# A change to a kernel

A Trainium2 kernel in raw Bass. Each change is traced through the code before it is run; then its result is given, and at the end why.

## The inputs

From the reference program:

~~~python
kernel_name = 'mk_prb_d1_jaxref_r8_9901a1'
~~~

The reference program's inputs, by name, type and shape:

~~~text
L0_attn_x: float32 [2, 512, 256]
L0_attn_Wq: float32 [256, 256]
L0_attn_Wk: float32 [256, 64]
L0_attn_Wv: float32 [256, 64]
L0_attn_Wo: float32 [256, 256]
L0_ffn_SU_ug: float32 [256]
L0_ffn_SU_dp: float32 [1024]
L0_ffn_Wscale_ug: float32 [2048]
L0_ffn_Wscale_dp: float32 [256]
L0_ffn_W_up: float32 [1024, 256]
L0_ffn_W_gate: float32 [1024, 256]
L0_ffn_W_down: float32 [256, 1024]
~~~

## The kernel

This version passes the check below. Parts that the changes do not touch are left out, as marked.

~~~python
from contextlib import ExitStack
import concourse.bass as bass
from concourse import mybir
ALU = mybir.AluOpType
ACT = mybir.ActivationFunctionType
AX = mybir.AxisListType
F32 = mybir.dt.float32
F32R = mybir.dt.float32r
BF16 = mybir.dt.bfloat16
P = 128
B, S, E = 2, 512, 256
TOK = B * S
NH, NKV = 16, 4
D = E // NH
R = NH // NKV
F = 1024
KE = E // P
KF = F // P
C = S // P
T = TOK // P
NG = B * NKV
# ... lines 22 to 24 left out
Q_PART = (0, 0, 0, 1, 1, 2)
K_PART = (0, 1, 2, 0, 1, 0)
# ... lines 27 to 46 stand in the diff
            return c.enter_context(nc.sbuf_tensor(name, shape, dt))
        def sem(name):
            return ctx.enter_context(nc.semaphore(name))
        q_stack = sb("q_stack", [P, B * NH, S], BF16)
        k_stack = sb("k_stack", [P, NG, S], BF16)
        v_ones = sb("v_ones", [P, B, C, NKV, 32], F32)
        cst_sb = sb("cst_sb", [P, 3, P], F32)
        ident = cst_sb[:, 0, :]
# ... lines 55 to 62 left out
        s_up = sb("s_up", [P, KF], F32)
        s_dp = sb("s_dp", [P, KE], F32)
        half = sb("half", [P, C], F32)
        stats = sb("stats", [P, T, 6], F32)
        mv = sb("mv", [P, T, 2], F32)
        var_eps = sb("var_eps", [P, T], F32)
        rstd = sb("rstd", [P, T], F32)
        rowmax = sb("rowmax", [P, NG, C, R], F32)
# ... lines 71 to 77 stand in the diff
            xh = sb("xh", [P, KE, TOK // 2], F32R, c)
            xl = sb("xl", [P, KE, TOK // 2], F32R, c)
            xh1 = sb("xh1", [P, KE, TOK // 2], F32R, c)
            xl1 = sb("xl1", [P, KE, TOK // 2], F32R, c)
# ... lines 82 to 89 stand in the diff
            vT = sb("vT", [P, B, S], F32, c)
            wqkv_sb = sb("wqkv_sb", [P, KE, 3 * P], F32, c)
            wqkv_h = sb("wqkv_h", [P, KE, 3 * P], F32R, c)
# ... lines 93 to 95 left out
            wgu_l = sb("wgu_l", [P, KE, 2 * F], F32R, c)
            fh = sb("fh", [P, KE, TOK], F32R, c)
            fl = sb("fl", [P, KE, TOK], F32R, c)
            silu = sb("silu", [P, 2, S], F32, c)
# ... lines 100 to 112 stand in the diff
        ld_wgu = [sem(f"ld_wgu{i}") for i in range(GU_RING)]
        ld_wo, ld_xT = sem("ld_wo"), sem("ld_xT")
# ... lines 115 to 121 stand in the diff
        filled = sem("filled")
        stat_done = sem("stat_done")
        rstd_done = sem("rstd_done")
        norm_done = sem("norm_done")
        xT_done = sem("xT_done")
        xh_done, xl_done = sem("xh_done"), sem("xl_done")
        wqkv_hi, wqkv_lo = sem("wqkv_hi"), sem("wqkv_lo")
        wgu_hi, wgu_lo = sem("wgu_hi"), sem("wgu_lo")
        tile_done = sem("tile_done")
        tile_first = sem("tile_first")
        tile_rest = sem("tile_rest")
        part_m, part_l = sem("part_m"), sem("part_l")
        vT_done = sem("vT_done")
        v_turned = sem("v_turned")
        v_ready = sem("v_ready")
        s_done = sem("s_done")
        max_done = sem("max_done")
        negmax_done = sem("negmax_done")
        negmaxT_done = sem("negmaxT_done")
# ... lines 141 to 147 stand in the diff
        pv_done = sem("pv_done")
        oT_out = sem("oT_out")
        o_turned = sem("o_turned")
        recip_done, o_done = sem("recip_done"), sem("o_done")
        down_done = sem("down_done")
        acc_done = sem("acc_done")
        wo_hi, wo_lo = sem("wo_hi"), sem("wo_lo")
        ot_done = sem("ot_done")
        oh_done, ol_done = sem("oh_done"), sem("ol_done")
        attn_done = sem("attn_done")
        y_done = sem("y_done")
        block = ctx.enter_context(nc.Block())
        def toks(b):
            return slice(b * S, (b + 1) * S)
        @block.sync
        def _(sp):
# ... lines 164 to 171 stand in the diff
                    sp.wait_ge(wgu_hi, n - GU_RING + 1)
                    sp.wait_ge(wgu_lo, n - GU_RING + 1)
                sp.dma_start(wgu_sb[:, n % GU_RING, :, :],
# ... lines 175 to 181 stand in the diff
                sp.wait_ge(part_m, j + 1)
                sp.wait_ge(part_l, j + 1)
                rows = slice(0, 64 if what == "kv" else P)
                sp.dma_start(parts_dram[j, rows], part[rows, j, :, :]).then_inc(st_parts[j], 16)
            def load_stack(j):
                b, what = TILES[STACKED[j]]
# ... lines 188 to 211 left out
            for g in range(NG):
                sp.wait_ge(negmaxT_done, g + 1)
                for p in range(2):
                    sp.dma_start(q_stack[MAX_ROW + p:MAX_ROW + p + 1, g * R:(g + 1) * R, :],
                                 negmaxT[p * R:(p + 1) * R, g % 2, :]).then_inc(st_max[g], 16)
            sp.wait_ge(h_done, len(FFN))
            sp.dma_start(acc[:, :, :], xT.rearrange("(k p) n -> p k n", p=P)).then_inc(ld_xT, 16)
            sp.dma_start(wo_sb[:, :, :], wo.rearrange("(k p) n -> p k n", p=P)).then_inc(ld_wo, 16)
# ... lines 220 to 235 stand in the diff
                                   ALU.pow).then_inc(rstd_done, 1)
                if b == 0:
                    pool.wait_ge(wqkv_hi, 1)
                    pool.wait_ge(ld_wqkv, 16)
                    pool.tensor_tensor(wqkv_l[:, :, :], wqkv_sb[:, :, :], wqkv_h[:, :, :].bitcast(F32),
                                       ALU.subtract).then_inc(wqkv_lo, 1)
            def gate_up_lo(n):
# ... lines 243 to 245 left out
                pool.tensor_tensor(wgu_l[:, :, cols], wgu_sb[:, n % GU_RING, :, :],
                                   wgu_h[:, :, cols].bitcast(F32), ALU.subtract).then_inc(wgu_lo, 1)
            def hadamard_stage(s):
                src, dst = (wd_b, wd_a) if s % 2 else (wd_a, wd_b)
# ... lines 250 to 262 stand in the diff
            hadamard_stage(1)
# ... lines 264 to 269 stand in the diff
                u = probs[:, g % 2, k, :]
                if k < 2:
# ... lines 272 to 276 left out
                    v, pattern = u.rearrange("p (h q) -> p h q", h=4)[:, :, 0:P], [[0, 4], [1, P]]
                pool.affine_select(out=v, in_=v, pattern=pattern, compare_op=ALU.is_ge, fill=0.0, base=0,
# ... lines 279 to 284 stand in the diff
            act.copy(ident_bf[:, :], ident).then_inc(consts_cast, 1)
            act.copy(mask_bf[:, :], cst_sb[:, 2, :]).then_inc(consts_cast, 1)
            def gate_up_hi(n):
                act.wait_ge(ld_wgu[n % GU_RING], 16 * (n // GU_RING + 1))
                act.copy(wgu_h[:, :, n * 2 * P:(n + 1) * 2 * P],
# ... lines 290 to 300 stand in the diff
                j = STACKED.index(i)
                if what == "kv":
                    act.copy(vT[64:P, b, :], ps[64:P, :]).then_inc(vT_done, 1)
                    act.copy(part[0:64, j, 0, :], ps[0:64, :]).then_inc(tile_first, 1)
                else:
                    act.copy(part[:, j, 0, :], ps).then_inc(tile_first, 1)
            def mid_part(i):
                if TILES[i][1][0] == "f":
                    return
                j = STACKED.index(i)
# ... lines 311 to 353 stand in the diff
                for t in range(b * C, (b + 1) * C):
                    dve.wait_ge(ld_x[t // 2], 16)
                    ins = dve.bn_stats(stats[:, t, :], x_sb[:, t, :])
                ins.then_inc(stat_done, 1)
                dve.wait_ge(stat_done, 3 * b + 1)
                for t in range(b * C, (b + 1) * C):
                    ins = dve.bn_aggr(mv[:, t, :], stats[:, t, :])
                ins.then_inc(stat_done, 1)
                dve.wait_ge(stat_done, 3 * b + 2)
                dve.tensor_scalar(var_eps[:, b * C:(b + 1) * C], mv[:, b * C:(b + 1) * C, 1], EPS, None,
                                  ALU.add).then_inc(stat_done, 1)
            def normalise(b):
                dve.wait_ge(rstd_done, b + 1)
                for t in range(b * C, (b + 1) * C):
                    dve.tensor_scalar(x_sb[:, t, :], x_sb[:, t, :], mv[:, t, 0:1], rstd[:, t:t + 1],
# ... lines 369 to 380 stand in the diff
                                      ALU.subtract).then_inc(tile_rest, 1)
                    return
                j = STACKED.index(i)
                rows = slice(0, 64 if what == "kv" else P)
                if j >= 2:
                    dve.wait_ge(part_l, j - 1)
                dve.tensor_tensor(rest[rows, j % 2, :], ps[rows, :], part[rows, j, 0, :],
                                  ALU.subtract).then_inc(tile_rest, 1)
            def low_part(i):
                if TILES[i][1][0] == "f":
                    return
                j = STACKED.index(i)
                rows = slice(0, 64 if TILES[i][1] == "kv" else P)
                dve.wait_ge(part_m, j + 1)
                dve.tensor_tensor(part[rows, j, 2, :], rest[rows, j % 2, :], part[rows, j, 1, :],
                                  ALU.subtract).then_inc(part_l, 1)
            def v_out(b):
# ... lines 398 to 404 stand in the diff
            dve.wait_ge(ld_vec, 16)
            for k in range(KE):
                for m in range(KE):
                    dve.tensor_scalar(had[:, k, m * P:(m + 1) * P], cst_sb[:, 1, :], su_ug[:, k:k + 1],
                                      -1.0 if k and m else 1.0, ALU.mult, ALU.mult).then_inc(had_ready, 1)
# ... lines 410 to 412 left out
            x_lo(0, 1)
            normalise(1)
            dve.tensor_scalar(s_gate[:, :], s_gate_raw, 1.0 / 16, None, ALU.mult).then_inc(scales_ready, 1)
# ... lines 416 to 432 stand in the diff
                dve.wait_ge(s_done, i + 1)
                u = bank[:, 2 * (i % 2):2 * (i % 2) + 2, :]
# ... lines 435 to 452 left out
            def negated_max(g):
                dve.wait_ge(max_done, NS * (g + 1))
                dve.tensor_scalar(negmax[:, g, :, 0, :], rowmax[:, g, :, :], -1.0, None,
                                  ALU.mult).then_inc(negmax_done, 1)
                dve.wait_ge(negmax_done, 2 * g + 1)
# ... lines 458 to 471 stand in the diff
                    if k == 2 and 2 * g + AHEAD < len(FFN):
                        gated(2 * g + AHEAD)
                negated_max(g)
                if 2 * g + AHEAD + 1 < len(FFN):
# ... lines 476 to 537 stand in the diff
                    for c in range(C):
# ... lines 539 to 590 stand in the diff
                    pe.wait_ge(wgu_lo, n + 1)
                    if u >= 2:
# ... lines 593 to 606 stand in the diff
                    ins = pe.transpose(out.bitcast(BF16)[0:2 * R, c * P:(c + 1) * P],
                                       negmax[:, g, c, :, :].rearrange("p a r -> p (a r)"), ident_bf[:, :])
                return ins
            def scores(g, k):
                b, kv = divmod(g, NKV)
                i = g * NS + k
                c, heads = S_UNITS[k]
                n = P * (c + 1)
                if i >= 2:
                    pe.wait_ge(max_done, i - 1)
                if k == 0:
                    pe.wait_ge(ld_stack[3 * b], 16 * TERMS)
                    pe.wait_ge(ld_stack[3 * b + 1 + kv // 2], 16 * TERMS)
                if k == MT_UNIT and g:
                    turn_max(g - 1, bank[:, 2 * (i % 2) + 1, :])
                u = bank[:, 2 * (i % 2):2 * (i % 2) + 2, :].rearrange("p u n -> p (u n)")
                for a, r in enumerate(heads):
                    at = a * (n if c < 2 else S)
                    pe.matmul(u[:, at:at + n], q_stack[0:MAX_ROW, g * R + r, c * P:(c + 1) * P],
                              k_stack[0:MAX_ROW, g, 0:n], start=True, stop=False)
# ... lines 627 to 659 stand in the diff
                    blocks = [(2 * (k - 2) + a, j, a * S + at) for a in range(2) for j, at in ((3, 0), (1, P))]
                else:
                    blocks = [(a, 2, a * 2 * P) for a in range(R)]
                for r, j, at in blocks:
                    ins = pe.matmul(u[:, at:at + S - j * P], k_stack[0:STACK, g, j * P:(j + 1) * P],
                                    q_stack[0:STACK, g * R + r, j * P:S], start=True, stop=True)
                ins.then_inc(t_done, 1)
# ... lines 667 to 740 stand in the diff
    import concourse.bacc as bacc
# ... lines 742 to 748 left out
    hadamard = np.array([[1.0]], np.float32)
    while hadamard.shape[0] < P:
        hadamard = np.block([[hadamard, hadamard], [hadamard, -hadamard]])
# ... lines 752 to 765 left out
    ins = [nc.dram_tensor(f"in_{name}", a.shape, mybir.dt.from_np(a.dtype), kind="ExternalInput").ap()
           for name, a in arrays.items()]
# ... lines 768 to 772 left out
~~~

## The check

Each version is built for the chip and then run in the instruction-level simulator with its race detector on. The run must end, and the outputs must be finite and agree with the reference within bounds. A version can fail by a data race, a semaphore race, a deadlock, NaN or inf, wrong values, a read of memory that it has not written, or a refusal by the build. The simulator fills memory that was never written with NaN and refuses most reads of bytes that still belong to an earlier tile.

## Change 1, to the kernel above

~~~diff
--- before.py
+++ after.py
@@ -27,20 +27,36 @@
 TERMS = len(Q_PART)
 MAX_ROW = TERMS * D
 STACK = MAX_ROW + 2
+PV_ORDER = (0, 1, 3, 2)
 TILES = [(b, what) for b in range(B) for what in ("kv", "q0", "q1", "f0", "f1")]
+TILE_BANK = (4, 5, 6, 7, 1, 0, 1, 2, 3, 0)
 STACKED = [i for i, (b, what) in enumerate(TILES) if what[0] != "f"]
-TRANSFORMED = [i for i, (b, what) in enumerate(TILES) if what[0] == "f"]
+TURN_BANK = ((0, 1), (2, 3))
+V_BANK = (0, 1)
+HAD_BANK = (2, 3, 6, 7)
+OPENING = [("T", 0), ("H", 0), (0,), (1,), ("T", 1), (2,), ("V", 0), (3,), (4,), ("F", 0), (5,), (6,),
+           ("F", 1), (7,), (8,), ("F", 2), (9,), ("V", 1), ("F", 3)]
+AHEAD = sum(step[0] == "F" for step in OPENING)
 S_UNITS = [(3, (0, 1)), (3, (2, 3)), (0, (0, 1, 2, 3)), (1, (0, 1, 2, 3)), (2, (0, 1)), (2, (2, 3))]
 NS = len(S_UNITS)
 MT_UNIT = 2
 NT = 5
 FFN = [(b, n) for b in range(B) for n in range(KF)]
-AHEAD = 2
+EARLY = 2
+H_RING = 4
+SLOTS = (NG - EARLY) * NT
+PAUSE = 3 * KF
 GU_RING = 4
-def psum_tile(i):
-    return 4 + i % 4
 def ffn_bank(u):
-    return 6 - 2 * (u % 2)
+    return 4 + 2 * (u % 2)
+def t_bank(i):
+    return 4 + 2 * (i % 2)
+def split_after(slot):
+    if slot % 3 == 0 and 0 < slot < PAUSE:
+        return slot // 3 + H_RING - 1
+    return {PAUSE + 1: KF + H_RING - 1, PAUSE + 4: KF + H_RING}.get(slot)
+def last_split():
+    return max(split_after(s) or 0 for s in range(SLOTS))
 def block_kernel(nc, x, xT, wqkv, wgu, wd, wo, vec, cst, yT, parts_dram):
     with ExitStack() as ctx:
         def sb(name, shape, dt, c=ctx):
@@ -71,7 +87,6 @@
         negmax = sb("negmax", [P, NG, C, 2, R], BF16)
         negmaxT = sb("negmaxT", [2 * R, 2, S], BF16)
         recip = sb("recip", [P, C, R], F32)
-        wd_a = sb("wd_a", [P, KF, E], F32)
         wd_b = sb("wd_b", [P, KF, E], F32)
         h_sb = [sb("h_b0", [P, KF, S], F32), None]
         with ExitStack() as c:
@@ -82,8 +97,11 @@
         xh, xl = [xh, xh1], [xl, xl1]
         h_sb[1] = sb("h_b1", [P, KF, S], F32)
         with ExitStack() as c:
+            wd_a = sb("wd_a", [P, KF, E], F32, c)
+        w2_h = sb("w2_h", [P, KF, E], F32R)
+        with ExitStack() as c:
             x_sb = sb("x_sb", [P, T, E], F32, c)
-        w2 = sb("w2", [P, KF, E], F32)
+        w2_l = sb("w2_l", [P, KF, E], F32R)
         with ExitStack() as c:
             part = sb("part", [P, len(STACKED), 3, S], BF16, c)
             rest = sb("rest", [P, 2, S], F32, c)
@@ -100,13 +118,16 @@
         probs = sb("probs", [P, 2, NT, 2 * S], F32)
         acc = sb("acc", [P, KE, TOK], F32)
         o_sb = sb("o_sb", [P, T, E], F32)
-        oT_sb = sb("oT_sb", [P, 2, S], F32)
+        with ExitStack() as c:
+            oT_sb = sb("oT_sb", [P, 2, S], F32, c)
+        out_sb = sb("out_sb", [P, 2, S], F32)
+        h_hi = sb("h_hi", [P, H_RING, S], F32R)
+        h_lo = sb("h_lo", [P, H_RING, S], F32R)
         oh = sb("oh", [P, KE, TOK], F32R)
         ol = sb("ol", [P, KE, TOK], F32R)
         wo_sb = sb("wo_sb", [P, KE, E], F32)
         wo_h = sb("wo_h", [P, KE, E], F32R)
         wo_l = sb("wo_l", [P, KE, E], F32R)
-        out_sb = sb("out_sb", [P, B * KE, S], F32)
         bank = ctx.enter_context(nc.psum_tensor("bank", [P, 8, S], F32))
         ld_x = [sem(f"ld_x{i}") for i in range(4)]
         ld_cst, ld_vec, ld_wqkv, ld_wd = sem("ld_cst"), sem("ld_vec"), sem("ld_wqkv"), sem("ld_wd")
@@ -115,7 +136,7 @@
         st_parts = [sem(f"st_parts{j}") for j in range(len(STACKED))]
         ld_stack = [sem(f"ld_stack{j}") for j in range(len(STACKED))]
         st_max = [sem(f"st_max{g}") for g in range(NG)]
-        st_y = sem("st_y")
+        st_y = [sem(f"st_y{i}") for i in range(B * KE)]
         consts_cast = sem("consts_cast")
         scales_ready = sem("scales_ready")
         had_ready = sem("had_ready")
@@ -141,7 +162,10 @@
         gate_done, up_done = sem("gate_done"), sem("up_done")
         silu_done, h_done = sem("silu_done"), sem("h_done")
         stage_done = sem("stage_done")
-        w2_made, w2_ready = sem("w2_made"), sem("w2_ready")
+        had_made, had_out = sem("had_made"), sem("had_out")
+        w2_hi, w2_lo = sem("w2_hi"), sem("w2_lo")
+        h_hi_done, h_lo_done = sem("h_hi_done"), sem("h_lo_done")
+        h_used = sem("h_used")
         t_done = sem("t_done")
         exp_done = sem("exp_done")
         probs_masked = sem("probs_masked")
@@ -164,8 +188,9 @@
             x_t = x.rearrange("(t p) e -> p t e", p=P)
             for i in range(4):
                 sp.dma_start(x_sb[:, 2 * i:2 * i + 2, :], x_t[:, 2 * i:2 * i + 2, :]).then_inc(ld_x[i], 16)
+            sp.dma_start(wqkv_sb[:, :, :], wqkv.rearrange("(k p) n -> p k n", p=P)).then_inc(ld_wqkv, 16)
+            sp.dma_start(wd_b[:, :, :], wd.rearrange("(k p) n -> p k n", p=P)).then_inc(ld_wd, 16)
             sp.dma_start(vec_sb[:, :], vec).then_inc(ld_vec, 16)
-            sp.dma_start(wqkv_sb[:, :, :], wqkv.rearrange("(k p) n -> p k n", p=P)).then_inc(ld_wqkv, 16)
             wgu_t = wgu.rearrange("(k p) n -> p k n", p=P)
             def load_gate_up(n):
                 if n >= GU_RING:
@@ -175,7 +200,6 @@
                              wgu_t[:, :, n * 2 * P:(n + 1) * 2 * P]).then_inc(ld_wgu[n % GU_RING], 16)
             for n in range(GU_RING):
                 load_gate_up(n)
-            sp.dma_start(wd_a[:, :, :], wd.rearrange("(k p) n -> p k n", p=P)).then_inc(ld_wd, 16)
             def store_stack(j):
                 b, what = TILES[STACKED[j]]
                 sp.wait_ge(tile_first, STACKED[j] + 1)
@@ -220,16 +244,15 @@
             for i in range(B * KE):
                 sp.wait_ge(y_done, i + 1)
                 b, m = divmod(i, KE)
-                sp.dma_start(yT[m * P:(m + 1) * P, toks(b)], out_sb[:, i, :]).then_inc(st_y, 16)
-            sp.wait_ge(st_y, 16 * B * KE)
+                sp.dma_start(yT[m * P:(m + 1) * P, toks(b)], out_sb[:, i % 2, :]).then_inc(st_y[i], 16)
+            for i in range(B * KE):
+                sp.wait_ge(st_y[i], 16)
         @block.gpsimd
         def _(pool):
-            pool.dma_start(cst_sb[:, :, :], cst.rearrange("(c p) n -> p c n", p=P)).then_inc(ld_cst, 16)
             pool.memset(half[:, :], -0.5).then_inc(filled, 1)
+            pool.wait_ge(filled, 1)
             pool.memset(v_ones[:, :, :, :, :], 1.0).then_inc(filled, 1)
             pool.wait_ge(filled, 2)
-            pool.memset(k_stack[MAX_ROW:MAX_ROW + 2, :, :], 1.0).then_inc(filled, 1)
-            pool.wait_ge(filled, 3)
             for b in range(B):
                 pool.wait_ge(stat_done, 3 * (b + 1))
                 pool.tensor_tensor(rstd[:, b * C:(b + 1) * C], var_eps[:, b * C:(b + 1) * C], half[:, :],
@@ -250,13 +273,14 @@
                 if s:
                     pool.wait_ge(stage_done, 2 * s)
                 else:
-                    pool.wait_ge(ld_wd, 16)
+                    pool.wait_ge(had_out, 4)
                 a = src[:, :, :].rearrange("p (u two w) n -> p two u (w n)", two=2, w=1 << s)
                 o = dst[:, :, :].rearrange("p (u two w) n -> p two u (w n)", two=2, w=1 << s)
                 pool.tensor_tensor(o[:, 0], a[:, 0], a[:, 1], ALU.add).then_inc(stage_done, 1)
                 pool.tensor_tensor(o[:, 1], a[:, 0], a[:, 1], ALU.subtract).then_inc(stage_done, 1)
             for n in range(4):
                 gate_up_lo(n)
+            pool.memset(k_stack[MAX_ROW:MAX_ROW + 2, :, :], 1.0).then_inc(filled, 1)
             hadamard_stage(0)
             gate_up_lo(4)
             gate_up_lo(5)
@@ -264,6 +288,9 @@
             gate_up_lo(6)
             gate_up_lo(7)
             hadamard_stage(2)
+            pool.wait_ge(w2_hi, 1)
+            pool.tensor_tensor(w2_l[:, :, :], wd_b[:, :, :], w2_h[:, :, :].bitcast(F32),
+                               ALU.subtract).then_inc(w2_lo, 1)
             for i in range(NG * NT):
                 g, k = divmod(i, NT)
                 pool.wait_ge(exp_done, i + 1)
@@ -279,6 +306,7 @@
                                    channel_multiplier=-1).then_inc(probs_masked, 1)
         @block.scalar
         def _(act):
+            act.dma_start(cst_sb[:, :, :], cst.rearrange("(c p) n -> p c n", p=P)).then_inc(ld_cst, 16)
             act.wait_ge(ld_wqkv, 16)
             act.copy(wqkv_h[:, :, :], wqkv_sb[:, :, :]).then_inc(wqkv_hi, 1)
             act.wait_ge(ld_cst, 16)
@@ -290,11 +318,11 @@
                          wgu_sb[:, n % GU_RING, :, :]).then_inc(wgu_hi, 1)
             def x_hi(b, k):
                 act.wait_ge(xT_done, KE * b + k + 1)
-                act.copy(xh[b][:, k, :], bank[:, KE * b + k, :]).then_inc(xh_done, 1)
+                act.copy(xh[b][:, k, :], bank[:, TURN_BANK[b][k], :]).then_inc(xh_done, 1)
             def tile_hi(i):
                 b, what = TILES[i]
                 act.wait_ge(tile_done, i + 1)
-                ps = bank[:, psum_tile(i), :]
+                ps = bank[:, TILE_BANK[i], :]
                 if what[0] == "f":
                     act.copy(fh[:, int(what[1]), toks(b)], ps).then_inc(tile_first, 1)
                     return
@@ -311,43 +339,71 @@
                 rows = slice(0, 64 if TILES[i][1] == "kv" else P)
                 act.wait_ge(tile_rest, i + 1)
                 act.copy(part[rows, j, 1, :], rest[rows, j % 2, :]).then_inc(part_m, 1)
-            x_hi(0, 0)
-            x_hi(0, 1)
-            gate_up_hi(0)
-            x_hi(1, 0)
-            x_hi(1, 1)
-            for i in range(len(TILES)):
-                tile_hi(i)
-                if i:
-                    mid_part(i - 1)
-                if i in (3, 4, 8):
-                    gate_up_hi({3: 1, 4: 2, 8: 3}[i])
-            mid_part(len(TILES) - 1)
-            act.wait_ge(scales_ready, 3)
-            for u, (b, n) in enumerate(FFN):
-                if 4 + u < KF:
-                    gate_up_hi(4 + u)
+            def gate(u):
+                b, n = FFN[u]
+                act.wait_ge(scales_ready, 3)
                 act.wait_ge(gate_done, u + 1)
                 if u >= 2:
                     act.wait_ge(h_done, u - 1)
                 act.activation(silu[:, u % 2, :], bank[:, ffn_bank(u), :], ACT.Silu,
                                scale=s_gate[:, n:n + 1]).then_inc(silu_done, 1)
+            last = None
+            for kind, *at in OPENING:
+                if kind == "T":
+                    x_hi(at[0], 0)
+                    x_hi(at[0], 1)
+                    gate_up_hi(at[0])
+                elif kind == "H":
+                    for q in range(4):
+                        act.wait_ge(had_made, q + 1)
+                        act.copy(wd_a[:, 2 * q:2 * q + 2, :],
+                                 bank[:, HAD_BANK[q], :].rearrange("p (k n) -> p k n", k=2)).then_inc(had_out, 1)
+                elif kind == "F":
+                    gate(at[0])
+                elif kind != "V":
+                    tile_hi(kind)
+                    if last is not None:
+                        mid_part(last)
+                    last = kind
+                    if kind in (4, 6):
+                        gate_up_hi({4: 2, 6: 3}[kind])
+            for u in range(AHEAD, len(FFN)):
+                if u < KF:
+                    gate_up_hi(u)
+                gate(u)
+                if u == len(FFN) - 4:
+                    act.wait_ge(stage_done, 6)
+                    act.copy(w2_h[:, :, :], wd_b[:, :, :]).then_inc(w2_hi, 1)
             def exps(i):
                 g, k = divmod(i, NT)
                 act.wait_ge(t_done, i + 1)
                 if g >= 2:
-                    act.wait_ge(pv_done, g - 1)
-                act.activation(probs[:, g % 2, k, :], bank[:, 2 * (i % 2):2 * (i % 2) + 2, :], ACT.Exp,
+                    act.wait_ge(pv_done, C * (g - 2) + (1, 1, 3, 3, 4)[k])
+                act.activation(probs[:, g % 2, k, :], bank[:, t_bank(i):t_bank(i) + 2, :], ACT.Exp,
                                scale=SCALE).then_inc(exp_done, 1)
+            def split_h(i):
+                b, n = divmod(i, KF)
+                if i >= H_RING:
+                    act.wait_ge(h_used, i - H_RING + 1)
+                else:
+                    act.wait_ge(h_done, len(FFN))
+                act.copy(h_hi[:, i % H_RING, :], h_sb[b][:, n, :]).then_inc(h_hi_done, 1)
             for i in range(NG * NT):
                 exps(i)
-                if i == 4:
+                slot = i - EARLY * NT
+                if i in (1, 3, 5, 7):
+                    split_h(i // 2)
+                if i == 8:
                     act.wait_ge(ld_wo, 16)
                     act.copy(wo_h[:, :, :], wo_sb[:, :, :]).then_inc(wo_hi, 1)
+                if slot >= 0 and split_after(slot) is not None:
+                    split_h(split_after(slot))
+            for i in range(last_split() + 1, B * KF):
+                split_h(i)
             for i in range(B * KE):
                 b, k = divmod(i, KE)
                 act.wait_ge(ot_done, i + 1)
-                act.copy(oh[:, k, toks(b)], bank[:, k, :]).then_inc(oh_done, 1)
+                act.copy(oh[:, k, toks(b)], bank[:, 4 + i, :]).then_inc(oh_done, 1)
         @block.vector
         def _(dve):
             def statistics(b):
@@ -369,12 +425,12 @@
                                       ALU.subtract, ALU.mult).then_inc(norm_done, 1)
             def x_lo(b, k):
                 dve.wait_ge(xh_done, KE * b + k + 1)
-                dve.tensor_tensor(xl[b][:, k, :], bank[:, KE * b + k, :], xh[b][:, k, :].bitcast(F32),
+                dve.tensor_tensor(xl[b][:, k, :], bank[:, TURN_BANK[b][k], :], xh[b][:, k, :].bitcast(F32),
                                   ALU.subtract).then_inc(xl_done, 1)
             def tile_lo(i):
                 b, what = TILES[i]
                 dve.wait_ge(tile_first, i + 1)
-                ps = bank[:, psum_tile(i), :]
+                ps = bank[:, TILE_BANK[i], :]
                 if what[0] == "f":
                     m = int(what[1])
                     dve.tensor_tensor(fl[:, m, toks(b)], ps, fh[:, m, toks(b)].bitcast(F32),
@@ -398,7 +454,7 @@
                 dve.wait_ge(v_turned, b + 1)
                 dve.wait_ge(filled, 2)
                 dve.tensor_copy(v_ones[:, b, :, :, 0:D],
-                                bank[:, 2 * b, 0:E].rearrange("p (c g d) -> p c g d", c=C, g=NKV)
+                                bank[:, V_BANK[b], 0:E].rearrange("p (c g d) -> p c g d", c=C, g=NKV)
                                 ).then_inc(v_ready, 1)
             statistics(0)
             dve.wait_ge(ld_cst, 16)
@@ -416,17 +472,26 @@
             dve.scalar_tensor_tensor(s_up[:, :], s_up_raw, 1.0 / 16, su_dp, ALU.mult,
                                      ALU.mult).then_inc(scales_ready, 1)
             dve.tensor_scalar(s_dp[:, :], s_dp_raw, 1.0 / 32, None, ALU.mult).then_inc(scales_ready, 1)
-            x_lo(1, 0)
-            x_lo(1, 1)
-            for i in range(len(TILES)):
-                tile_lo(i)
-                if i:
-                    low_part(i - 1)
-                if i == 3:
-                    v_out(0)
-                if i == 8:
-                    v_out(1)
-            dve.wait_ge(scales_ready, 3)
+            def gated(u):
+                b, n = FFN[u]
+                dve.wait_ge(up_done, u + 1)
+                dve.wait_ge(silu_done, u + 1)
+                dve.scalar_tensor_tensor(h_sb[b][:, n, :], bank[:, ffn_bank(u) + 1, :], s_up[:, n:n + 1],
+                                         silu[:, u % 2, :], ALU.mult, ALU.mult).then_inc(h_done, 1)
+            last = None
+            for kind, *at in OPENING[2:]:
+                if kind == "T":
+                    x_lo(1, 0)
+                    x_lo(1, 1)
+                elif kind == "V":
+                    v_out(at[0])
+                elif kind == "F":
+                    gated(at[0])
+                elif kind != "H":
+                    tile_lo(kind)
+                    if last is not None:
+                        low_part(last)
+                    last = kind
             def unit_max(g, k):
                 i = g * NS + k
                 c, heads = S_UNITS[k]
@@ -458,14 +523,6 @@
                 dve.scalar_tensor_tensor(negmax[:, g, :, 1, :], rowmax[:, g, :, :], -1.0,
                                          negmax[:, g, :, 0, :], ALU.mult, ALU.subtract
                                          ).then_inc(negmax_done, 1)
-            def gated(u):
-                b, n = FFN[u]
-                dve.wait_ge(up_done, u + 1)
-                dve.wait_ge(silu_done, u + 1)
-                dve.scalar_tensor_tensor(h_sb[b][:, n, :], bank[:, ffn_bank(u) + 1, :], s_up[:, n:n + 1],
-                                         silu[:, u % 2, :], ALU.mult, ALU.mult).then_inc(h_done, 1)
-            for u in range(AHEAD):
-                gated(u)
             for g in range(NG):
                 for k in range(NS):
                     unit_max(g, k)
@@ -476,62 +533,83 @@
                     gated(2 * g + AHEAD + 1)
             dve.wait_ge(s_done, NG * NS + 1)
             turned_max(NG - 1, bank[:, 1, :])
-            for q in range(4):
-                dve.wait_ge(w2_made, q + 1)
-                dve.tensor_copy(w2[:, 2 * q:2 * q + 2, :],
-                                bank[:, 4 + q, :].rearrange("p (k n) -> p k n", k=2)).then_inc(w2_ready, 1)
             def oT(g):
-                dve.wait_ge(pv_done, g + 1)
-                dve.tensor_copy(oT_sb[:, g % 2, :], bank[:, 4 + g % 2, :]).then_inc(oT_out, 1)
+                dve.wait_ge(pv_done, C * (g + 1))
+                dve.tensor_copy(oT_sb[:, g % 2, :], bank[:, 0, :]).then_inc(oT_out, 1)
             def normalised(g):
                 b, kv = divmod(g, NKV)
                 dve.wait_ge(o_turned, g + 1)
-                v = bank[:, 6, :].rearrange("p (c r w) -> p c r w", c=C, r=R)
+                v = bank[:, 1, :].rearrange("p (c r w) -> p c r w", c=C, r=R)
                 dve.reciprocal(recip[:, :, :], v[:, :, :, D]).then_inc(recip_done, 1)
                 dve.wait_ge(recip_done, g + 1)
                 o = o_sb[:, b * C:(b + 1) * C, kv * R * D:(kv + 1) * R * D]
                 dve.tensor_tensor(o.rearrange("p c (r d) -> p c r d", r=R), v[:, :, :, 0:D],
                                   recip[:, :, :].unsqueeze(3).to_broadcast([P, C, R, D]),
                                   ALU.mult).then_inc(o_done, 1)
-            def add_ffn(d):
-                b, m = divmod(d, KE)
-                dve.wait_ge(down_done, d + 1)
+            def split_h(i):
+                b, n = divmod(i, KF)
+                dve.wait_ge(h_hi_done, i + 1)
+                dve.tensor_tensor(h_lo[:, i % H_RING, :], h_sb[b][:, n, :],
+                                  h_hi[:, i % H_RING, :].bitcast(F32), ALU.subtract).then_inc(h_lo_done, 1)
+            def add_ffn(b):
+                dve.wait_ge(down_done, b + 1)
                 dve.wait_ge(ld_xT, 16)
-                dve.scalar_tensor_tensor(acc[:, m, toks(b)], bank[:, 7, :], s_dp[:, m:m + 1],
-                                         acc[:, m, toks(b)], ALU.mult, ALU.add).then_inc(acc_done, 1)
+                for m in range(KE):
+                    dve.scalar_tensor_tensor(acc[:, m, toks(b)], bank[:, 2 + m, :], s_dp[:, m:m + 1],
+                                             acc[:, m, toks(b)], ALU.mult, ALU.add).then_inc(acc_done, 1)
+            def turned_lo(i):
+                b, k = divmod(i, KE)
+                dve.wait_ge(oh_done, i + 1)
+                dve.tensor_tensor(ol[:, k, toks(b)], bank[:, 4 + i, :], oh[:, k, toks(b)].bitcast(F32),
+                                  ALU.subtract).then_inc(ol_done, 1)
+            def result(i):
+                b, m = divmod(i, KE)
+                dve.wait_ge(attn_done, i + 1)
+                dve.wait_ge(acc_done, i + 1)
+                if i >= 2:
+                    dve.wait_ge(st_y[i - 2], 16)
+                dve.tensor_tensor(out_sb[:, i % 2, :], bank[:, 4 + i, :], acc[:, m, toks(b)],
+                                  ALU.add).then_inc(y_done, 1)
+            for i in range(H_RING):
+                split_h(i)
             dve.wait_ge(wo_hi, 1)
             dve.tensor_tensor(wo_l[:, :, :], wo_sb[:, :, :], wo_h[:, :, :].bitcast(F32),
                               ALU.subtract).then_inc(wo_lo, 1)
-            for p in range(1, NG):
-                if p >= 2:
-                    normalised(p - 2)
-                if p in (2, 5):
-                    add_ffn(p // 3)
-                oT(p - 1)
-            add_ffn(2)
+            for slot in range(SLOTS):
+                g, k = divmod(slot + EARLY * NT, NT)
+                if k == 1 and g >= 3:
+                    normalised(g - 3)
+                if split_after(slot) is not None:
+                    split_h(split_after(slot))
+                if slot == PAUSE:
+                    add_ffn(0)
+                if k == 4:
+                    oT(g - 2)
+            normalised(NG - 3)
+            oT(NG - 2)
+            split_h(last_split() + 1)
             normalised(NG - 2)
             oT(NG - 1)
+            split_h(last_split() + 2)
+            turned_lo(0)
+            turned_lo(1)
             normalised(NG - 1)
-            add_ffn(3)
-            for b in range(B):
-                for k in range(KE):
-                    dve.wait_ge(oh_done, KE * b + k + 1)
-                    dve.tensor_tensor(ol[:, k, toks(b)], bank[:, k, :], oh[:, k, toks(b)].bitcast(F32),
-                                      ALU.subtract).then_inc(ol_done, 1)
+            for i in range(last_split() + 3, B * KF):
+                split_h(i)
+            turned_lo(2)
+            turned_lo(3)
+            add_ffn(1)
             for i in range(B * KE):
-                b, m = divmod(i, KE)
-                dve.wait_ge(attn_done, i + 1)
-                dve.wait_ge(acc_done, i + 1)
-                dve.tensor_tensor(out_sb[:, i, :], bank[:, 2 + i % 2, :], acc[:, m, toks(b)],
-                                  ALU.add).then_inc(y_done, 1)
+                result(i)
         @block.tensor
         def _(pe):
             def three_passes(out, wh, wl, vh, vl):
                 n = len(wh)
                 for k in range(n):
                     pe.matmul(out, wh[k], vh[k], start=k == 0, stop=False)
-                    pe.matmul(out, wh[k], vl[k], start=False, stop=False)
-                    ins = pe.matmul(out, wl[k], vh[k], start=False, stop=k == n - 1)
+                    pe.matmul(out, wl[k], vh[k], start=False, stop=False)
+                for k in range(n):
+                    ins = pe.matmul(out, wh[k], vl[k], start=False, stop=k == n - 1)
                 return ins
             def turn_x(b):
                 for k in range(KE):
@@ -539,52 +617,43 @@
                         t = b * C + c
                         if k == 0:
                             pe.wait_ge(norm_done, t + 1)
-                        ins = pe.transpose(bank[:, KE * b + k, c * P:(c + 1) * P],
+                        ins = pe.transpose(bank[:, TURN_BANK[b][k], c * P:(c + 1) * P],
                                            x_sb[:, t, k * P:(k + 1) * P], ident)
                     ins.then_inc(xT_done, 1)
             def projection(i):
                 b, what = TILES[i]
-                if i >= 4:
-                    pe.wait_ge(tile_first, i - 3)
-                    pe.wait_ge(tile_rest, i - 3)
-                    if TILES[i - 4][1] == "kv":
-                        pe.wait_ge(vT_done, TILES[i - 4][0] + 1)
+                if i in (2, 3):
+                    pe.wait_ge(had_out, i + 1)
+                elif i == 5:
+                    pe.wait_ge(v_ready, 1)
+                elif i == 6:
+                    pe.wait_ge(tile_rest, 5)
+                elif i == 7:
+                    pe.wait_ge(xl_done, 2 * KE)
+                elif i == 9:
+                    pe.wait_ge(vT_done, 2)
+                    pe.wait_ge(tile_rest, 6)
                 ks = range(KE)
                 if what[0] == "f":
                     m = slice(int(what[1]) * P, (int(what[1]) + 1) * P)
-                    out = bank[:, psum_tile(i), :]
+                    out = bank[:, TILE_BANK[i], :]
                     for k in ks:
                         pe.matmul(out, had[:, k, m], xh[b][:, k, :], start=k == 0, stop=False)
                         ins = pe.matmul(out, had[:, k, m], xl[b][:, k, :], start=False, stop=k == KE - 1)
                 else:
                     m = {"q0": 0, "q1": 1, "kv": 2}[what]
                     m = slice(m * P, (m + 1) * P)
-                    ins = three_passes(bank[:, psum_tile(i), :], [wqkv_h[:, k, m] for k in ks],
+                    ins = three_passes(bank[:, TILE_BANK[i], :], [wqkv_h[:, k, m] for k in ks],
                                        [wqkv_l[:, k, m] for k in ks], [xh[b][:, k, :] for k in ks],
                                        [xl[b][:, k, :] for k in ks])
                 ins.then_inc(tile_done, 1)
             def turn_v(b):
                 pe.wait_ge(vT_done, b + 1)
+                pe.wait_ge(*((tile_rest, 7) if b else (xl_done, KE)))
                 for c in range(C):
-                    ins = pe.transpose(bank[:, 2 * b, c * 64:(c + 1) * 64],
+                    ins = pe.transpose(bank[:, V_BANK[b], c * 64:(c + 1) * 64],
                                        vT[64:P, b, c * P:(c + 1) * P], ident[64:P, 64:P])
                 ins.then_inc(v_turned, 1)
-            pe.wait_ge(ld_cst, 16)
-            turn_x(0)
-            pe.wait_ge(wqkv_lo, 1)
-            pe.wait_ge(xl_done, KE)
-            for i in range(0, 3):
-                projection(i)
-            turn_x(1)
-            turn_v(0)
-            pe.wait_ge(had_ready, KE * KE)
-            for i in range(3, 5):
-                projection(i)
-            pe.wait_ge(xl_done, 2 * KE)
-            for i in range(5, 10):
-                projection(i)
-                if i == 6:
-                    turn_v(1)
             def gate_or_up(u, which):
                 b, n = FFN[u]
                 if which == 0:
@@ -593,14 +662,22 @@
                         pe.wait_ge(silu_done, u - 1)
                 elif u >= 2:
                     pe.wait_ge(h_done, u - 1)
-                if u < 2:
-                    pe.wait_ge(tile_rest, 7 + 2 * u + which)
+                else:
+                    pe.wait_ge(tile_rest, 2 * u + which + 1)
+                    pe.wait_ge(vT_done, 1)
                 m = slice((2 * n + which) * P, (2 * n + which + 1) * P)
                 ks = range(KE)
                 ins = three_passes(bank[:, ffn_bank(u) + which, :], [wgu_h[:, k, m] for k in ks],
                                    [wgu_l[:, k, m] for k in ks], [fh[:, k, toks(b)] for k in ks],
                                    [fl[:, k, toks(b)] for k in ks])
                 ins.then_inc(up_done if which else gate_done, 1)
+            def hadamard():
+                pe.wait_ge(ld_wd, 16)
+                for q in range(4):
+                    for j in (2 * q, 2 * q + 1):
+                        ins = pe.matmul(bank[:, HAD_BANK[q], (j % 2) * E:(j % 2 + 1) * E], cst_sb[:, 1, :],
+                                        wd_b[:, j, :], start=True, stop=True)
+                    ins.then_inc(had_made, 1)
             def turn_max(g, out):
                 pe.wait_ge(negmax_done, 2 * (g + 1))
                 for c in range(C):
@@ -627,33 +704,16 @@
                     ins = pe.matmul(u[:, at + n - P:at + n], ident_bf[:, :], mask_bf[:, :],
                                     start=False, stop=True)
                 ins.then_inc(s_done, 1)
-            pe.wait_ge(consts_cast, 2)
-            for u in range(AHEAD):
-                gate_or_up(u, 0)
-                gate_or_up(u, 1)
-            pe.wait_ge(v_ready, 2)
-            for g in range(NG):
-                for k in range(NS):
-                    scores(g, k)
-                    u = 2 * g + AHEAD + k // 3
-                    if u < len(FFN) and k in (1, 2, 3, 5):
-                        gate_or_up(u, k in (2, 5))
-            pe.wait_ge(max_done, NG * NS)
-            turn_max(NG - 1, bank[:, 1, :]).then_inc(s_done, 1)
-            pe.wait_ge(stage_done, 6)
-            pe.wait_ge(h_done, len(FFN))
-            for q in range(4):
-                for j in (2 * q, 2 * q + 1):
-                    ins = pe.matmul(bank[:, 4 + q, (j % 2) * E:(j % 2 + 1) * E], cst_sb[:, 1, :],
-                                    wd_b[:, j, :], start=True, stop=True)
-                ins.then_inc(w2_made, 1)
             def transposed_scores(g, k):
                 i = g * NT + k
                 if i >= 2:
                     pe.wait_ge(exp_done, i - 1)
+                else:
+                    pe.wait_ge(h_done, len(FFN))
                 if k == 0:
                     pe.wait_ge(st_max[g], 32)
-                u = bank[:, 2 * (i % 2):2 * (i % 2) + 2, :].rearrange("p u n -> p (u n)")
+                    pe.wait_ge(filled, 3)
+                u = bank[:, t_bank(i):t_bank(i) + 2, :].rearrange("p u n -> p (u n)")
                 if k < 2:
                     blocks = [(2 * k + a, 0, a * S) for a in range(2)]
                 elif k < 4:
@@ -667,74 +727,123 @@
             def weighted_values(g, j):
                 b, kv = divmod(g, NKV)
                 pe.wait_ge(probs_masked, g * NT + {0: 2, 1: 4, 3: 4, 2: 5}[j])
-                if j == 0 and g >= 2:
-                    pe.wait_ge(oT_out, g - 1)
+                if j == 0 and g:
+                    pe.wait_ge(oT_out, g)
                 for r in range(R):
                     unit, at = {0: (r // 2, r % 2 * S), 1: (2 + r // 2, r % 2 * S + P),
                                 3: (2 + r // 2, r % 2 * S), 2: (4, r * 2 * P)}[j]
-                    ins = pe.matmul(bank[32 * r:32 * (r + 1), 4 + g % 2, j * P:S], v_ones[:, b, j, kv, :],
+                    ins = pe.matmul(bank[32 * r:32 * (r + 1), 0, j * P:S], v_ones[:, b, j, kv, :],
                                     probs[:, g % 2, unit, at:at + S - j * P], start=j == 0, stop=j == 2,
                                     skip_group_check=True)
-                if j == 2:
-                    ins.then_inc(pv_done, 1)
+                ins.then_inc(pv_done, 1)
             def turn_o(g):
                 pe.wait_ge(oT_out, g + 1)
                 if g:
                     pe.wait_ge(o_done, g)
                 for c in range(C):
-                    ins = pe.transpose(bank[:, 6, c * P:(c + 1) * P], oT_sb[:, g % 2, c * P:(c + 1) * P], ident)
+                    ins = pe.transpose(bank[:, 1, c * P:(c + 1) * P], oT_sb[:, g % 2, c * P:(c + 1) * P], ident)
                 ins.then_inc(o_turned, 1)
             def down():
-                for d in range(B * KE):
-                    b, m = divmod(d, KE)
+                for b in range(B):
+                    if b:
+                        pe.wait_ge(acc_done, KE * b)
                     for n in range(KF):
-                        if n == 0 and d:
-                            pe.wait_ge(acc_done, d)
-                        ins = pe.matmul(bank[:, 7, :], w2[:, n, m * P:(m + 1) * P], h_sb[b][:, n, :],
-                                        start=n == 0, stop=n == KF - 1)
-                        if n == KF - 1:
-                            ins.then_inc(down_done, 1)
-                        yield
+                        i = b * KF + n
+                        pe.wait_ge(h_hi_done, i + 1)
+                        pe.wait_ge(h_lo_done, i + 1)
+                        hi, lo = h_hi[:, i % H_RING, :], h_lo[:, i % H_RING, :]
+                        for m in range(KE):
+                            out, ms = bank[:, 2 + m, :], slice(m * P, (m + 1) * P)
+                            pe.matmul(out, w2_h[:, n, ms], hi, start=n == 0, stop=False)
+                            yield
+                            pe.matmul(out, w2_l[:, n, ms], hi, start=False, stop=False)
+                            yield
+                            ins = pe.matmul(out, w2_h[:, n, ms], lo, start=False, stop=n == KF - 1)
+                            if m == KE - 1:
+                                ins.then_inc(h_used, 1)
+                            yield
+                    pe.sem_inc(down_done, 1)
+            def turn_attention(b):
+                pe.wait_ge(o_done, NKV * (b + 1))
+                for k in range(KE):
+                    for c in range(C):
+                        ins = pe.transpose(bank[:, 4 + KE * b + k, c * P:(c + 1) * P],
+                                           o_sb[:, b * C + c, k * P:(k + 1) * P], ident)
+                    ins.then_inc(ot_done, 1)
+            def project_out(b):
+                pe.wait_ge(ol_done, KE * (b + 1))
+                pe.wait_ge(wo_lo, 1)
+                ks = range(KE)
+                for m in range(KE):
+                    ms = slice(m * P, (m + 1) * P)
+                    three_passes(bank[:, 4 + KE * b + m, :], [wo_h[:, k, ms] for k in ks],
+                                 [wo_l[:, k, ms] for k in ks], [oh[:, k, toks(b)] for k in ks],
+                                 [ol[:, k, toks(b)] for k in ks]).then_inc(attn_done, 1)
+            pe.wait_ge(ld_cst, 16)
+            for kind, *at in OPENING:
+                if kind == "T":
+                    turn_x(at[0])
+                elif kind == "H":
+                    hadamard()
+                elif kind == "V":
+                    turn_v(at[0])
+                elif kind == "F":
+                    gate_or_up(at[0], 0)
+                    gate_or_up(at[0], 1)
+                else:
+                    projection(kind)
+            pe.wait_ge(consts_cast, 2)
+            pe.wait_ge(v_ready, 2)
+            pe.wait_ge(tile_rest, len(TILES))
+            for g in range(NG):
+                for k in range(NS):
+                    scores(g, k)
+                    u = 2 * g + AHEAD + k // 3
+                    if u < len(FFN):
+                        if k in (1, 2, 3, 5):
+                            gate_or_up(u, k in (2, 5))
+                    elif k < NT:
+                        transposed_scores(g - (NG - EARLY), k)
+            pe.wait_ge(max_done, NG * NS)
+            turn_max(NG - 1, bank[:, 1, :]).then_inc(s_done, 1)
             steps = down()
-            pe.wait_ge(w2_ready, 4)
-            PV_ORDER = (0, 1, 3, 2)
-            for g in range(NG):
-                for k in range(NT):
-                    transposed_scores(g, k)
-                    if g and k < 4:
-                        weighted_values(g - 1, PV_ORDER[k])
-                    if g >= 2 and k == 1:
-                        turn_o(g - 2)
-                    if k in (0, 2, 4):
-                        next(steps)
+            pe.wait_ge(negmaxT_done, NG)
+            pe.wait_ge(w2_lo, 1)
+            for slot in range(SLOTS):
+                g, k = divmod(slot + EARLY * NT, NT)
+                if k == 0:
+                    weighted_values(g - 2, 0)
+                    if g >= 3:
+                        turn_o(g - 3)
+                if k == 2:
+                    weighted_values(g - 2, 3)
+                transposed_scores(g, k)
+                if k == 1:
+                    weighted_values(g - 2, 1)
+                if k == 3:
+                    weighted_values(g - 2, 2)
+                if slot != PAUSE:
+                    next(steps)
+                    next(steps)
+            turn_o(NG - 3)
+            for j in PV_ORDER:
+                weighted_values(NG - 2, j)
+            next(steps)
+            next(steps)
+            turn_attention(0)
             turn_o(NG - 2)
-            next(steps)
             for j in PV_ORDER:
                 weighted_values(NG - 1, j)
+            for _ in range(6):
+                next(steps)
             turn_o(NG - 1)
+            for _ in range(6):
+                next(steps)
+            turn_attention(1)
+            project_out(0)
             for _ in steps:
                 pass
-            pe.wait_ge(exp_done, NG * NT)
-            pe.wait_ge(wo_lo, 1)
-            for b in range(B):
-                pe.wait_ge(o_done, NKV * (b + 1))
-                if b:
-                    pe.wait_ge(ol_done, KE)
-                for k in range(KE):
-                    for c in range(C):
-                        ins = pe.transpose(bank[:, k, c * P:(c + 1) * P],
-                                           o_sb[:, b * C + c, k * P:(k + 1) * P], ident)
-                    ins.then_inc(ot_done, 1)
-            for b in range(B):
-                pe.wait_ge(ol_done, KE * (b + 1))
-                for m in range(KE):
-                    if b:
-                        pe.wait_ge(y_done, m + 1)
-                    ks = range(KE)
-                    ms = slice(m * P, (m + 1) * P)
-                    three_passes(bank[:, 2 + m, :], [wo_h[:, k, ms] for k in ks], [wo_l[:, k, ms] for k in ks],
-                                 [oh[:, k, toks(b)] for k in ks],
-                                 [ol[:, k, toks(b)] for k in ks]).then_inc(attn_done, 1)
+            project_out(1)
 def kernel(L0_attn_x, L0_attn_Wq, L0_attn_Wk, L0_attn_Wv, L0_attn_Wo, L0_ffn_SU_ug, L0_ffn_SU_dp,
            L0_ffn_Wscale_ug, L0_ffn_Wscale_dp, L0_ffn_W_up, L0_ffn_W_gate, L0_ffn_W_down):
     import numpy as np
~~~

### Trace

1. The hunks, in order.
- Constants: `TILE_BANK`, `TURN_BANK`, `V_BANK`, `HAD_BANK`, `OPENING`, `H_RING`, `SLOTS`, `PAUSE`, `split_after`.
- SBUF: `wd_a` becomes scoped ahead of `w2_h`, `x_sb` ahead of `w2_l`, and `oT_sb` ahead of `out_sb`. `h_hi` and `h_lo` are added, and `out_sb` shrinks to two slots.
- Semaphores: `st_y` becomes a list; `had_made`, `had_out`, `w2_hi`, `w2_lo`, `h_hi_done`, `h_lo_done`, `h_used` are added.
- Sync: load order, the `wd` load into `wd_b`, per-slot stores.
- Pool: the constants load moves to Act, the `k_stack` memset moves later, stage 0 waits on `had_out`, and `w2_l` is made.
- Act and Vector: both walk `OPENING`, then the slots with `split_h`.
- Tensor: `three_passes` is reordered, `projection`, `turn_v` and `gate_or_up` get new waits, `hadamard` is added, `down` is rewritten, and the opening and tail are re-sequenced.

2. SBUF growth. `wd_a` and `w2_h` are 8*256*4 = 8 KiB each. `h_hi` and `h_lo` are 4*512*4 = 8 KiB each. `out_sb` falls from 8 to 4 KiB and stands after the scoped `oT_sb` of 4 KiB. Net growth is near 8 KiB. Several allocations are left out, so the total cannot be formed.

3. Operand legality. `h_hi`, `h_lo`, `w2_h`, `w2_l` are F32R for matmuls, and subtraction uses `.bitcast(F32)`. Pool touches only SBUF: `w2_l`, `wd_b`, `w2_h`. Nothing illegal shows.

4. `hadamard()` on the Tensor queue: `pe.wait_ge(ld_wd, 16)` covers `wd_b`, and `pe.wait_ge(ld_cst, 16)` before the loop covers `cst_sb[:, 1, :]`. It writes banks 2, 3, 6, 7 with `had_made` reaching 1 to 4. Act waits `had_made, q + 1` and copies to `wd_a`. Pool stage 0 waits `had_out, 4`. That chain closes.

5. Projections. The removed opening had `pe.wait_ge(wqkv_lo, 1)`, `pe.wait_ge(xl_done, KE)` and `pe.wait_ge(had_ready, KE * KE)`. Do they reappear before their readers? The PE sequence is now `ld_cst`, `turn_x(0)`, `hadamard()`, `projection(0)`. The branches in `projection` are `i in (2, 3)`, 5, 6, 7 and 9, so i = 0 has no wait. `projection(0)` calls `three_passes` on `wqkv_h`, `wqkv_l`, `xh[0]`, `xl[0]`.

6. Does an earlier wait imply them? `turn_x(0)` waits `norm_done` up to 4, raised by Vector after `rstd_done`. `xh[0]` is written by Act in `x_hi(0, k)` after `xT_done`, which `turn_x(0)` itself raises. PE then waits only for `ld_wd`, a DMA. So no wait on PE between `xT_done` and `projection(0)` can be reached through `xh_done` or `xl_done`. The writes of `xh[0]` and `xl[0]` come after PE's own transposes and nothing returns to PE. The `xl_done, KE` wait does return, in `turn_v(0)`, but `OPENING` puts `("V", 0)` after tiles 0, 1 and 2.

7. The skill overview says the engines run in parallel and synchronize only through semaphores. The matmul `pe.matmul(out, wh[k], vh[k], start=k == 0, stop=False)` in tile 0 therefore reads `xh[0]` unordered with `act.copy(xh[b][:, k, :], ...)`. The same holds for `xl[0]` against `x_lo`, and for `wqkv_l` against the Pool subtraction. This is a read-after-write pair with no edge, whatever the timing.

8. Later readers. `projection(3)` reads `had`, whose `had_ready` is no longer awaited by PE. By then `turn_v(0)` has waited `xl_done, KE`; lines 410 to 412, which may hold `x_lo(0, 0)`, are left out, but `x_lo(0, 1)` follows the `had` loop in Vector code, so the count of KE can be met only after it. `had` is probably covered. `projection(5)` reads `xh[1]` and `xl[1]`, yet `xl_done, 2 * KE` is awaited only for i = 7. Its own wait, `v_ready, 1`, comes after Vector's `x_lo(1, 0)` and `x_lo(1, 1)` in `OPENING[2:]` order, so that one has an edge.

9. Banks 2 and 3. `hadamard` writes them for q = 0, 1, Act reads them, and `turn_x(1)` rewrites them as `TURN_BANK[1]`. `turn_x(1)` waits only `norm_done` 5 to 8. Vector's `normalise(1)` waits `rstd_done, 2` and follows `x_lo(0, 1)`, which needs `xh_done` 2. Act copies banks 2 and 3 after `x_hi(0, 1)`. No printed line sends `had_out` 1 or 2 to that path; `projection(2)` waits `had_out, 3` only afterwards. This is a second unordered pair, Act reading PSUM against PE writing.

10. The down steps. KF = 8, KE = 2 and three matmuls give 48 yields per batch. Slots 0 to 23 call `next` twice, 48 in all, so the generator stands on the last yield and `pe.sem_inc(down_done, 1)` is not yet emitted. Slot 24 is `PAUSE` and calls none. Slot 25 is (g, k) = (7, 0), and the PE queue first carries `weighted_values(5, 0)` with `pe.wait_ge(oT_out, 5)`.

11. Vector at slot 24 is (6, 4): `add_ffn(0)` first waits `down_done, 1`, then `oT(4)` raises `oT_out` to 5 (earlier `oT` at slots 4, 9, 14, 19). PE waits for `oT_out` 5 before emitting `down_done`, and Vector waits for `down_done` before `oT_out` 5. That is a certain cycle, but it lies far later in the run than step 7.

12. The same `sem_inc` is separate from the producing matmul. The skill's PSUM page says an increment on a trailing nop, a sequencer instruction, is not a completion signal and should sit on the matmul or on a drain. How this builder lowers `sem_inc` is not shown, so it is left as a further doubt.

13. Ring of `h_hi`: slots are reused after `h_used, i - H_RING + 1`, raised on the last matmul of step i. That closes. `out_sb` is guarded by `st_y[i - 2], 16`, one semaphore per store, which also closes.

14. Weighing. The first fault met is at the first projection: PE reads `xh[0]`, `xl[0]` and `wqkv_l` with no wait, and the race detector needs only the missing edge. The unordered reuse of banks 2 and 3 follows shortly after. The cycle at slots 24 and 25 would stop the run later if it were reached, and unwritten or NaN reads at tile 0 are a possible other face of the same missing waits. The forecast is a data race, with a hang as the second candidate.

Verdict before the run: it fails with a data race (chance of passing: 3 in 100).

### Result

The version failed with a data race.

~~~text
RaceCondition: Single-core race (core 0)
READ(xh) without proper synchronization with prior op WRITE(xh) which is Activation instruction #5, but this READ is only synchronized with Activation instructions through #0.
Prior Instruction I-318 : ACT TensorCopy wait:S[xT_done]>=1 out=[dt.float32r@xh_set:[[1024, 128], [1, 512]]] in=[dt.float32@bank_set:[[4096, 128], [1, 512]]]  update:S[xh_done]++1
Current Instruction I-1043 :  PE Matmult out=[dt.float32@bank_set+2048:[[4096, 128], [1, 512]]] in=[dt.float32r@xh_set:[[1024, 128], [1, 512]], dt.float32r@wqkv_h_set+256:[[768, 128], [1, 128]]] start_tensor_calc=True stop_tensor_calc=False tile_size=(128, 128) tile_position=(0, 0) 
~~~

## Trying a fix

Step 7 found it: I-1043 is `projection(0)` reading `xh`, I-318 is `x_hi(0, 0)`, with nothing bringing `xh_done` to PE. Steps 9 and 11 also hold. The same slip recurs at `gate_or_up(0, 0)`: its `else` skips `which == 0`, and `fh`, `fl` need `tile_rest` 5.

~~~diff
--- before.py
+++ after.py
@@ -174,5 +174,4 @@
         o_turned = sem("o_turned")
         recip_done, o_done = sem("recip_done"), sem("o_done")
-        down_done = sem("down_done")
         acc_done = sem("acc_done")
         wo_hi, wo_lo = sem("wo_hi"), sem("wo_lo")
@@ -553,5 +552,5 @@
                                   h_hi[:, i % H_RING, :].bitcast(F32), ALU.subtract).then_inc(h_lo_done, 1)
             def add_ffn(b):
-                dve.wait_ge(down_done, b + 1)
+                dve.wait_ge(h_used, KF * (b + 1))
                 dve.wait_ge(ld_xT, 16)
                 for m in range(KE):
@@ -613,4 +612,6 @@
                 return ins
             def turn_x(b):
+                if b:
+                    pe.wait_ge(had_out, 2)
                 for k in range(KE):
                     for c in range(C):
@@ -623,5 +624,8 @@
             def projection(i):
                 b, what = TILES[i]
-                if i in (2, 3):
+                if i == 0:
+                    pe.wait_ge(wqkv_lo, 1)
+                    pe.wait_ge(xl_done, KE)
+                elif i in (2, 3):
                     pe.wait_ge(had_out, i + 1)
                 elif i == 5:
@@ -663,6 +667,6 @@
                 elif u >= 2:
                     pe.wait_ge(h_done, u - 1)
-                else:
-                    pe.wait_ge(tile_rest, 2 * u + which + 1)
+                if u < 2:
+                    pe.wait_ge(tile_rest, 5)
                     pe.wait_ge(vT_done, 1)
                 m = slice((2 * n + which) * P, (2 * n + which + 1) * P)
@@ -763,5 +767,4 @@
                                 ins.then_inc(h_used, 1)
                             yield
-                    pe.sem_inc(down_done, 1)
             def turn_attention(b):
                 pe.wait_ge(o_done, NKV * (b + 1))
~~~

`xl_done` 2 and `wqkv_lo` order tile 0 behind every operand; `had_out` 2 frees banks 2 and 3; `tile_rest` 5 covers `fh`, `fl` and banks 4 to 7. `h_used` 8 arrives from slot 23's matmul, so `add_ffn(0)` no longer waits on slot 25. Every new wait counts work that the other queues reach before needing PE again. The left-out Sync and Vector lines remain the main risk, with a later hidden race behind them. Chance of passing: 82 in 100.

The patched version failed with a data race.

~~~text
RaceCondition: Serialization hazard (Pool instruction with Q7 core 6 writing SBUF partitions 96-111 then Pool instruction with Q7 core 0 writing SBUF partitions 96-111): the earlier instruction is Pool instruction #14 and engine Pool is only synchronized with Pool instructions through #11 when the current instruction issues; two Q7 cores both reading, or both writing, the same 16 SBUF partitions at the same time can corrupt data and hang the Pool engine (seen on trn2 hardware). Make the Pool engine wait for the earlier instruction's completion before it issues the current one.
Earlier instruction:
I-204 :  PL TensorTensor wait:S[ld_wgu3]>=16 out=[dt.float32r@wgu_l_set+768:[[4096, 128], [2048, 2], [1, 256]]] in=[dt.float32@wgu_sb_set+1536:[[2048, 128], [1, 512]], dt.float32@wgu_h_set+768:[[4096, 128], [2048, 2], [1, 256]]] op=AluOpType.subtract  update:S[wgu_lo]++1
Current instruction:
[cut]
~~~

### A second try, on top of the first

The first race is gone, and one that it hid now shows. Pool instruction #14, I-204, is `gate_up_lo(3)`: all 128 partitions, so core 6 writes 96-111. The current instruction is cut. In the printed order it is the moved `k_stack` memset, which starts at `MAX_ROW` = 6 * 16 = 96. Cores count from the operand's start partition, so core 0 writes there. Pool's synchronization reaches only #11, since queue order does not hold the cores together. Change 1 moved the memset and dropped its waits on both sides. The same slip follows it: `hadamard_stage(0)` spans 128 partitions and awaits `had_out`, not `filled` 3, so core 6 can meet the memset's core 0. The repair needs Pool to wait for `wgu_lo` 4 before the memset and for `filled` 3 after.

~~~diff
--- before.py
+++ after.py
@@ -280,5 +280,7 @@
             for n in range(4):
                 gate_up_lo(n)
+            pool.wait_ge(wgu_lo, 4)
             pool.memset(k_stack[MAX_ROW:MAX_ROW + 2, :, :], 1.0).then_inc(filled, 1)
+            pool.wait_ge(filled, 3)
             hadamard_stage(0)
             gate_up_lo(4)
~~~

`wgu_lo` 4 is raised by #14 itself, and `filled` 3 by the memset, so both neighbours are separated. Each wait names work that Pool has already issued, so neither can form a new cycle, and later increments of `wgu_lo` follow the waits. Other printed Pool compute operands span all partitions from 0. What remains is a further race in the later phases or in left-out lines. Chance of passing: 85 in 100.

The patched version passed the check.

The run confirms that the patches together pass the check; the patched version was not run on a chip. They cure both reported races. The second try is wrong that the waits on both sides were dropped: the change dropped only Pool's `filled` 3 wait, and `pool.wait_ge(filled, 2)` now stands ahead of `gate_up_lo(3)`, so it does not order the memset behind that instruction. The first try's remark that every new wait counts work of the other queues does not fit `h_used`, which counts PE's own matmuls. `xl_done` before tile 0 orders more than its first matmuls need. Some overlap of Pool's cores is given up. No run tested the `had_out`, `tile_rest`, `h_used` or `filled` 3 hunk alone.

## Why change 1 failed

The deciding rule is the one in step 7: engines run in parallel and synchronize only through semaphores. Before the change, the opening `pe.wait_ge(xl_done, KE)` protected tile 0, since it came after `xh_done` through Vector. A chip could be harmed too, as PE may read `xh` before it is written; not run.

The second fault has its own rule: consecutive Pool instructions are not a barrier between Q7 cores (the skill's GPSIMD page), and, by the message, two cores must not both read or both write the same 16 partitions at once. Before the change, `filled` waits stood right before and after the `k_stack` memset.

The trace in hindsight. The forecast was right. Steps 5 to 7 decided it.

The first result settles the `xh[0]` pair alone. Steps 9 to 11 recount correctly: 48 yields are spent by slot 23, `oT_out` is 4 before slot 24, and 5 is needed at slot 25. The patched version breaks that cycle by waiting for `h_used`; neither the hang nor the reuse of banks 2 and 3 was seen in a run. Step 12's doubt falls away with the removed `sem_inc`. Step 8 rests partly on left-out lines, and step 14's NaN remark is a guess.

Step 1 lists the moved memset, but no step asks which Pool instructions now surround it. The early read of `fh` and `fl` was missed as well.

To carry over. When an opening sequence is rebuilt as a step table and its standalone waits are deleted, list every operand of the first step that reads each buffer and find a wait, on the reading engine and before that step, that comes after each producer, directly or through another engine. Do the same for the earlier readers of each buffer that a step overwrites. When a Pool instruction moves, check the Pool instructions around it, as far as the next wait for their completion, for other cores on the same partitions.
